# A change to a kernel

A Trainium2 kernel in Tile for eight cores. Each change is traced through the code before it is run; then its result is given, and at the end why.

## The inputs

From the reference program:

~~~python
kernel_name = 'mk_conv_attn_hybrid_d2_conv_nchw128_340f67'
~~~

The reference program's inputs, by name, type and shape, before any split over the cores:

~~~text
x: bfloat16 [8, 128, 64, 64]
L0_conv_W_in: bfloat16 [128, 512]
L0_conv_conv_w: bfloat16 [256, 2]
L0_conv_conv_b: bfloat16 [256]
L0_conv_W_x: bfloat16 [256, 40]
L0_conv_W_dt: bfloat16 [8, 256]
L0_conv_b_dt: bfloat16 [256]
L0_conv_A_log: bfloat16 [256, 16]
L0_conv_D: bfloat16 [256]
L0_conv_W_out: bfloat16 [256, 128]
L0_conv_gn_gamma: bfloat16 [128]
L0_conv_gn_beta: bfloat16 [128]
L1_attn_W1: bfloat16 [256, 16]
L1_attn_b1: bfloat16 [16]
L1_attn_w2: bfloat16 [16, 1]
L1_attn_b2: bfloat16 [1]
L1_ffn_gate_w: bfloat16 [64, 128]
L1_ffn_gate_b: bfloat16 [64]
L1_ffn_weight1: bfloat16 [64, 129, 512]
L1_ffn_weight2: bfloat16 [64, 513, 128]
~~~

## The kernel

This version passes the check below. Parts that the changes do not touch are left out, as marked.

~~~python
import numpy as np
import concourse.bass as bass
import concourse.tile as tile
from concourse import mybir
from concourse.libnrt import PhysicalAddress, get_dma_mask_from_physical, logical_to_physical_core_id
from concourse.kernels.custom_comms.mesh import (
    tile_mesh_alltoall_device,
)
BF = mybir.dt.bfloat16
F32 = mybir.dt.float32
ALU = mybir.AluOpType
AF = mybir.ActivationFunctionType
# ... lines 13 to 32 left out
class _Act:
# ... lines 34 to 38 left out
    def _after(self, ins, first):
        info = mybir.DependencyInfo(mybir.DependencyClass.NoSync, mybir.DependencyReason.DATA)
        self.tc.add_manual_dep(ins.ins, first.ins.name, info, reason="act table order")
    def activation(self, *args, **kw):
        i = self.sc.activation(*args, **kw)
        if self.load is not None:
            self._after(i, self.load)
        self.since.append(i)
        return i
    def table(self, name):
        load = self.sc.preload_act_table_set(name)
        for i in self.since:
            self._after(load, i)
        if self.load is not None and not self.since:
            self._after(load, self.load)
        self.load, self.since = load, []
def kernel(tc: tile.TileContext, ins: dict, outs: list) -> None:
    nc = tc.nc
    V, G, T = nc.vector, nc.gpsimd, nc.tensor
    S = _Act(tc)
# ... lines 59 to 66 left out
    with tc.tile_pool(name="outer", bufs=1) as op:
# ... lines 68 to 93 left out
        S.dma_start(out=ident[:], in_=ident_d[:, :])
        S.dma_start(out=grp[:], in_=grp_d[:, :])
        G.dma_start(out=identb[:], in_=ident_d[:, :])
        G.dma_start(out=upper[:], in_=upper_d[:, :])
# ... lines 98 to 100 left out
        with (
            tc.tile_pool(name="mam", bufs=1) as mp,
            tc.tile_pool(name="mw", bufs=2) as mw,
            tc.tile_pool(name="mw3", bufs=3) as mw3,
            tc.tile_pool(name="bcp", bufs=5) as bcp,
            tc.tile_pool(name="tmpp", bufs=1) as tmpp,
        ):
# ... lines 108 to 120 left out
            sz = mp.tile([128, 2, 2, 2048], BF, name="sz")
# ... lines 122 to 129 left out
            for i, k in enumerate(("L0_conv_conv_b", "L0_conv_b_dt", "L0_conv_D")):
                for h in range(2):
                    G.dma_start(out=smallb[:, 2 * i + h : 2 * i + h + 1], in_=col(ins[k][128 * h : 128 * (h + 1)]))
            G.dma_start(out=smallb[:, 6:7], in_=col(ins["L0_conv_gn_gamma"][:]))
            G.dma_start(out=smallb[:, 7:8], in_=col(ins["L0_conv_gn_beta"][:]))
# ... lines 135 to 138 left out
            V.tensor_scalar(bdt30[:], small[:, 2:4], -1.0, 30.0, op0=ALU.mult, op1=ALU.add)
            V.memset(c30[:], 30.0)
            bm30 = mp.tile([128, 2], F32, name="bm30")
            V.tensor_scalar(bm30[:], small[:, 2:4], -30.0, None, op0=ALU.add)
# ... lines 143 to 149 left out
            G.dma_start(out=sgn[:], in_=signs_d[:, :])
# ... lines 151 to 156 left out
            d0 = {
                "dt": mw.tile([128, 2, 2, 512], F32, name="dt"),
                "dts": mw.tile([128, 2, 512], F32, name="dts"),
                "u": mw.tile([128, 2, 2, 512], BF, name="u"),
            }
            tmp0 = [tmpp.tile([128, 2, 512], F32, name="sptmp"), mw.tile([128, 2, 512], F32, name="yg")]
            S.table("silu_and_others")
            with tc.tile_pool(name="pps", bufs=4, space=bass.MemoryType.PSUM) as pps:
                for half in range(2):
# ... lines 166 to 183 left out
                    if half == 0:
                        for h in range(2):
# ... lines 186 to 188 left out
                            V.tensor_scalar(d0["dt"][:, h, :, :], ps[:], small[:, 2 + h : 3 + h], None, op0=ALU.add)
                            V.tensor_scalar(tmp0[h][:], ps[:], small[:, 2 + h : 3 + h], 30.0, op0=ALU.add, op1=ALU.min)
                for p in range(2):
                    for h in range(2):
                        for half in range(2):
# ... lines 194 to 197 left out
                            S.activation(sz[:, h, p, 1024 * half : 1024 * half + 1024], ps[:], AF.Silu)
# ... lines 199 to 209 left out
                gq = mw.tile([128, 8, 128], F32, name="yg")
# ... lines 211 to 222 left out
                V.tensor_reduce(gn[:], gq[:], axis=mybir.AxisListType.X, op=ALU.add)
# ... lines 224 to 228 left out
            S.table("natural_log_exp_and_others")
            S.activation(aneg[:], alogb[:], AF.Exp)
            V.tensor_scalar(aneg[:], aneg[:], -1.0, None, op0=ALU.mult)
            with (
                tc.tile_pool(name="psq", bufs=4, space=bass.MemoryType.PSUM) as psq,
                tc.tile_pool(name="psy", bufs=1, space=bass.MemoryType.PSUM) as psy,
            ):
                ch = {}
                it = {}
                def bcast(ap):
                    return ap.unsqueeze(1).to_broadcast([128, 2, 512])
                def prep_mm(c, h, p):
                    d = ch.setdefault(c, {})
                    ks = slice(512 * c, 512 * c + 512)
                    if "dt" not in d:
                        d["dt"] = mw.tile([128, 2, 2, 512], F32, name="dt")
                        d["dts"] = mw.tile([128, 2, 512], F32, name="dts")
                        d["u"] = mw.tile([128, 2, 2, 512], BF, name="u")
                    if p == 0:
                        d["tmp"] = tmpp.tile([128, 2, 512], F32, name="sptmp")
                    tmp = d["tmp"]
                    ps = psq.tile([128, 512], F32, name="q")
                    T.matmul(ps[:], wdt[:, 128 * h : 128 * h + 128], xd[0:8, p, ks], start=True, stop=True)
                    S.activation(d["dt"][:, h, p, :], ps[:], AF.Relu, bias=bm30[:, h : h + 1])
                    S.activation(tmp[:, p, :], ps[:], AF.Relu, scale=-1.0, bias=bdt30[:, h : h + 1])
                def prep_act(c, h):
                    tmp = ch[c]["tmp"]
                    S.activation(tmp[:], tmp[:], AF.Exp, scale=-1.0, bias=c30[:])
# ... lines 257 to 263 stand in the diff
                def prep_dts(c, h):
                    d = ch[c]
                    G.tensor_tensor(d["dts"][:, h, :], d["dt"][:, h, 0, :], d["dt"][:, h, 1, :], op=ALU.add)
                def prep_cb1(c):
                    d = ch[c]
                    ks = slice(512 * c, 512 * c + 512)
                    bc16 = mw.tile([16, 2, 512], BF, name="bc16")
                    for z in range(2):
# ... lines 272 to 297 stand in the diff
                    d = it[i] = {}
                    d["bc"] = bc = bcp.tile([128, 2, 2, 512], BF, name="bc")
                    for z in range(2):
                        nc.sync.dma_start(out=bc[:, z, :, :], in_=bc_dram[16 * z + n : 16 * z + n + 1, :, ks].partition_broadcast(128))
                def exps(i):
                    c, n = divmod(i, 16)
                    d, k = it[i], ch[c]
                    d["P"] = mw3.tile([128, 2, 512], F32, name="P")
                    d["a"] = mw3.tile([128, 2, 2, 512], BF, name="a")
                    for h in range(2):
                        S.activation(d["a"][:, h, :, :], k["dt"][:, h, :, :], AF.Exp, scale=aneg[:, h, n : n + 1])
                        S.activation(d["P"][:, h, :], k["dts"][:, h, :], AF.Exp, scale=aneg[:, h, n : n + 1])
                def b_even(i):
                    d, k = it[i], ch[i // 16]
                    d["be"] = mw3.tile([128, 2, 512], BF, name="be")
                    V.tensor_tensor(d["be"][:], k["u"][:, :, 0, :], bcast(d["bc"][:, 0, 0, :]), op=ALU.mult)
                def b_odd(i):
                    d, k = it[i], ch[i // 16]
                    d["bo"] = mw3.tile([128, 2, 512], BF, name="bo")
                    G.tensor_tensor(d["bo"][:], k["u"][:, :, 1, :], bcast(d["bc"][:, 0, 1, :]), op=ALU.mult)
                def m_op(i):
                    d = it[i]
                    d["m"] = mw.tile([128, 2, 512], BF, name="m")
                    V.tensor_tensor(d["m"][:], d["a"][:, :, 1, :], d["be"][:], op=ALU.mult)
                def q_mm(i):
                    d = it[i]
                    d["q"] = [psq.tile([128, 512], F32, name="q") for _ in range(2)]
# ... lines 325 to 328 left out
                def h_init(i):
                    c, n = divmod(i, 16)
                    d = it[i]
                    d["H"] = H = mw3.tile([128, 2, 514], BF, name="H")
                    if c == 0:
                        G.memset(H[:, :, 0:1], 0.0)
                    else:
                        S.copy(H[:, :, 0:1], st[:, n, :].unsqueeze(2))
                def scan(i, h):
                    c, n = divmod(i, 16)
                    d = it[i]
                    V.tensor_tensor_scan(d["H"][:, h, 1:513], d["P"][:, h, :], d["q"][h][:], 0.0 if c == 0 else st[:, n, h : h + 1], op0=ALU.mult, op1=ALU.add)
                def st_copy(i):
                    c, n = divmod(i, 16)
                    if c < 3:
                        S.copy(st[:, n, :].unsqueeze(2), it[i]["H"][:, :, 512:513])
                def ca_op(i):
                    d = it[i]
                    d["ca"] = mw.tile([128, 2, 512], BF, name="ca")
                    V.tensor_tensor(d["ca"][:], d["a"][:, :, 0, :], bcast(d["bc"][:, 1, 0, :]), op=ALU.mult)
                def ge_op(i):
                    d = it[i]
                    d["ge"] = mw.tile([128, 2, 512], BF, name="ge")
                    V.tensor_tensor(d["ge"][:], d["ca"][:], d["H"][:, :, 0:512], op=ALU.mult)
# ... lines 353 to 359 stand in the diff
                    d, k = it[i], ch[c]
                    if n == 0:
                        k["ye"] = psy.tile([128, 2, 512], F32, name="ye")
                        k["yo"] = psy.tile([128, 2, 512], F32, name="yo")
                        for h in range(2):
                            T.matmul(k["ye"][:, h, :], diagd[:, h, :], xh[:, h, 0, ks], start=True, stop=False)
                            T.matmul(k["ye"][:, h, :], identb[:], k["wcb"][:, h, :], start=False, stop=False)
                            T.matmul(k["yo"][:, h, :], diagd[:, h, :], xh[:, h, 1, ks], start=True, stop=False)
                    for h in range(2):
                        T.matmul(k["ye"][:, h, :], identb[:], d["ge"][:, h, :], start=False, stop=(n == 15))
                    for h in range(2):
                        T.matmul(k["yo"][:, h, :], identb[:], d["go"][:, h, :], start=False, stop=(n == 15))
                    del it[i]
                def gate_act(c):
                    k = ch[c]
                    k["yg"] = mw.tile([128, 2, 2, 512], BF, name="yg")
                    for p, y in enumerate(("ye", "yo")):
                        S.activation(k["yg"][:, :, p, :], k[y][:], AF.Copy)
                def gate_mul(c):
                    k = ch[c]
                    ks = slice(512 * c, 512 * c + 512)
                    for p in range(2):
                        V.tensor_tensor(k["yg"][:, :, p, :], k["yg"][:, :, p, :], sz[:, :, p, ks], op=ALU.mult)
                def proj(c, p):
                    k = ch[c]
                    ps = psq.tile([128, 512], F32, name="q")
                    for h in range(2):
                        T.matmul(ps[:], wout[:, h, :], k["yg"][:, h, p, :], start=(h == 0), stop=(h == 1))
                    ov = o_sb[:, 1024 * c : 1024 * c + 1024].rearrange("c (k p) -> c p k", p=2)
                    j = 2 * c + p
                    S.activation(ov[:, p, :], ps[:], AF.Identity, accum_out=gstat[:, 0, j : j + 1])
                    sq = mw.tile([128, 512], BF, name="sq")
                    S.activation(sq[:], ps[:], AF.Square, accum_out=gstat[:, 1, j : j + 1])
                ch[0] = d0
                for h in range(2):
                    S.activation(tmp0[h][:], tmp0[h][:], AF.Exp)
                    S.activation(tmp0[h][:], tmp0[h][:], AF.Ln, bias=1.0)
                    d0["tmp"] = tmp0[h]
                    V.tensor_tensor(d0["dt"][:, h, :, :], d0["dt"][:, h, :, :], tmp0[h][:], op=ALU.max)
# ... lines 399 to 405 stand in the diff
                gnv = gn[:].rearrange("p (i z) -> p i z", z=2)
                V.tensor_tensor(gb1[:], gb1[:], gnv[:, :, 0], op=ALU.add)
                V.tensor_tensor(gb1[:], gb1[:], gnv[:, :, 1], op=ALU.add)
                V.tensor_scalar(gb1[:], gb1[:], SAFE, None, op0=ALU.is_gt)
                V.tensor_reduce(gcol[:, 0:1], gb1[:], axis=mybir.AxisListType.X, op=ALU.max)
                V.memset(gcol[:, 1:2], 1.0)
                ps = psq.tile([128, 512], F32, name="q")
                T.matmul(ps[0:1, 0:1], gcol[:, 0:1], gcol[:, 1:2], start=True, stop=True)
                V.tensor_copy(flag[:], ps[0:1, 0:1])
                for i in range(4):
                    load(i)
                E = mybir.EngineType
                with tc.manual_schedule(engines={E.PE, E.DVE, E.Pool, E.Activation}):
                    for i in range(2):
                        exps(i)
                        b_even(i)
                        b_odd(i)
                    m_op(0)
# ... lines 424 to 430 stand in the diff
                            pieces = prep_pieces(c + 1)
                        if i + 4 < 64:
                            load(i + 4)
                        if n == 1 and c > 0:
                            gate_act(c - 1)
                        scan(i, 0)
                        if i + 1 < 64:
                            h_init(i + 1)
                            m_op(i + 1)
                            q_mm(i + 1)
                        scan(i, 1)
                        ge_op(i)
                        if i + 2 < 64:
                            b_odd(i + 2)
                            exps(i + 2)
                        st_copy(i)
                        go_op(i)
                        if i + 1 < 64:
                            ca_op(i + 1)
                        if i + 2 < 64:
                            b_even(i + 2)
                        if i > 0:
# ... lines 453 to 467 stand in the diff
            lg = tp.tile([64, L], F32, name="lg")
            cand = tp.tile([64, 64], F32, name="cand")
            ncm = tp.tile([64, 8], F32, name="ncm")
            csum = tp.tile([64, 8], F32, name="csum")
            xln2 = tp.tile([128, 32, 128], BF, name="xln2")
            fw1 = tp.tile([128, 8, 512], BF, name="fw1")
            fw1b = tp.tile([8, 512], BF, name="fw1b")
            fw2 = tp.tile([128, 8, 4, 128], BF, name="fw2")
            fw2b = tp.tile([8, 128], BF, name="fw2b")
            sel8 = tp.tile([8, 8, 8], BF, name="sel8")
            Eall = tp.tile([64, L], BF, name="Eall")
            top = tp.tile([64, 8], F32, name="top")
            gm = tp.tile([64, 4], F32, name="gm")
            sc8 = tp.tile([64, 8], F32, name="sc8")
            al8 = tp.tile([64, 8], F32, name="al8")
            dg = tp.tile([64, 8, 64], BF, name="dg")
            def topk_scalars(act):
                V.max(top[:], cand[:])
                V.tensor_scalar(gm[:, 0:1], top[:, 0:1], -1.0, None, op0=ALU.mult)
                act.activation(sc8[:], ncm[:], AF.Exp, scale=-1.0, bias=gm[:, 0:1])
                V.scalar_tensor_tensor(al8[:], sc8[:], 1.0, csum[:], op0=ALU.mult, op1=ALU.mult, accum_out=gm[:, 1:2])
                V.reciprocal(gm[:, 2:3], gm[:, 1:2])
                V.tensor_scalar(al8[:], sc8[:], gm[:, 2:3], None, op0=ALU.mult)
                for c in range(8):
                    V.tensor_scalar(dg[:, c, :], identb[0:64, 0:64], al8[:, c : c + 1], None, op0=ALU.mult)
# ... lines 493 to 498 stand in the diff
                with (
                    tc.tile_pool(name="aw1", bufs=1) as aw1,
                    tc.tile_pool(name="aw", bufs=2) as aw,
                    tc.tile_pool(name="aw3", bufs=3) as aw3,
                    tc.tile_pool(name="aps", bufs=3, space=bass.MemoryType.PSUM) as dps,
                    tc.tile_pool(name="aps1", bufs=1, space=bass.MemoryType.PSUM) as nps,
                ):
                    nc.sync.dma_start(out=fw1[:], in_=ins["L1_ffn_weight1"][:, 0:128, :].rearrange("e d h -> d e h"))
                    nc.sync.dma_start(out=fw1b[:], in_=ins["L1_ffn_weight1"][:, 128, :])
                    for e in range(8):
# ... lines 509 to 514 stand in the diff
                    T.matmul(ps[:, 0:2], grp[:], gs[:], start=True, stop=True)
                    V.tensor_copy(gsc[:, 0:2], ps[:, 0:2])
# ... lines 517 to 525 stand in the diff
                    for lo_, hi_ in ((0, 512), (512, 1024), (1024, 2048), (2048, 3072), (3072, 4096)):
                        S.activation(o_sb[:, lo_:hi_], o_sb[:, lo_:hi_], AF.Silu, scale=gsc[:, 5:6], bias=gsc[:, 7:8])
                    for i in range(8):
                        cs = slice(512 * i, 512 * i + 512)
                        (V if i < 2 else G).tensor_tensor(o_sb[:, cs], o_sb[:, cs], xt[:, 2 + 512 * i : 514 + 512 * i], op=ALU.add)
                    S.table("natural_log_exp_and_others")
                    fe, tl, un = {}, {}, {}
                    early = [True]
                    def scratch(shape, dt):
                        if early[0]:
                            return dps.tile(shape, dt, name="d")
                        return nps.tile(shape, dt, name="x")
                    def stats(src, mv):
                        st6 = aw1.tile([128, 4, 6], F32, name="st6")
                        for k in range(4):
                            V.bn_stats(st6[:, k, :], src[:, k, :])
# ... lines 542 to 550 stand in the diff
                        for k in range(4):
                            t0 = 512 * c + 128 * k
                            T.transpose(ps[:, k, :], o_sb[:, t0 : t0 + 128], ident[:])
                        V.tensor_copy(ttok[:, 4 * c : 4 * c + 4, :], ps[:])
                    def f_stat(c):
# ... lines 556 to 563 stand in the diff
                            V.tensor_scalar(xln[:, 4 * c + k, 0:128], ttok[:, 4 * c + k, :], mv[:, k, 0:1], mv[:, k, 2:3], op0=ALU.subtract, op1=ALU.mult)
                    def f_tr(c):
                        psb = scratch([128, 512], BF)
                        for k in range(4):
                            T.transpose(psb[:, 128 * k : 128 * k + 128], xln[:, 4 * c + k, 0:128], identb[:])
                        fe[c]["xlt"] = aw.tile([128, 512], BF, name="xlt")
                        V.tensor_copy(fe[c]["xlt"][:], psb[:])
                    def f_fg(c, z):
                        d = fe[c]
                        ps = scratch([128, 512], F32)
                        T.matmul(ps[0:16, :], w1t[:, z, :], d["xlt"][:], start=True, stop=True)
                        if z == 0:
                            d["f"] = aw.tile([16, 512], BF, name="f")
                            V.tensor_scalar(d["f"][:], ps[0:16, :], b1f[:], None, op0=ALU.add)
                            d["U"] = aw3.tile([128, 4, 512], BF, name="U")
                            d["UN"] = aw3.tile([128, 4, 512], BF, name="UN")
                        else:
                            d["g"] = aw.tile([16, 512], BF, name="g")
                            V.tensor_copy(d["g"][:], ps[0:16, :])
                    def x_mm(c, z, i):
                        ps = dps.tile([128, 512], F32, name="d")
                        fe[c]["x", z, i] = ps
                        T.matmul(ps[:], sgn[:, 128 * i : 128 * i + 128], fe[c]["g" if z else "f"][:], start=True, stop=True)
                    def x_act(c, z, i):
                        d = fe[c]
                        ps = d.pop(("x", z, i))
                        if z == 0:
                            S.activation(d["U"][:, i, :], ps[:], AF.Exp)
                            V.tensor_scalar(d["UN"][:, i, :], d["U"][:, i, :], coef[:, i : i + 1], None, op0=ALU.mult)
# ... lines 593 to 599 stand in the diff
                        rec = aw1.tile([128, 4], F32, name="rec")
                        V.tensor_scalar(rec[:], av[:, :, 128], 1e-10, None, op0=ALU.add)
                        V.reciprocal(rec[:], rec[:])
                        d["t2"] = t2 = aw.tile([128, 4, 128], F32, name="t2")
                        for k in range(4):
                            V.scalar_tensor_tensor(t2[:, k, :], av[:, k, 0:128], rec[:, k : k + 1], ttok[:, 4 * c + k, :], op0=ALU.mult, op1=ALU.add)
                    def t_stat(c):
# ... lines 607 to 614 stand in the diff
                        xf = aw1.tile([128, 4, 128], F32, name="xf")
                        for k in range(4):
                            V.tensor_scalar(xf[:, k, :], d["t2"][:, k, :], mv[:, k, 0:1], mv[:, k, 2:3], op0=ALU.subtract, op1=ALU.mult)
                        hi = xln2[:, 4 * c : 4 * c + 4, :]
                        d["lo"] = lo_ = aw1.tile([128, 4, 128], BF, name="lo")
                        eng = V if c == 7 else G
                        eng.tensor_copy(hi, xf[:])
                        eng.tensor_tensor(lo_[:], xf[:], hi, op=ALU.subtract)
                    def t_tr(c):
                        d = tl[c]
                        ps = scratch([128, 2, 4, 128], BF)
                        for k in range(4):
                            T.transpose(ps[:, 0, k, :], xln2[:, 4 * c + k, :], identb[:])
                        for k in range(4):
# ... lines 629 to 631 left out
                    def t_lg(c):
                        d = tl[c]
                        cs = slice(512 * c, 512 * c + 512)
                        ps = scratch([128, 512], F32)
                        for z in range(2):
                            T.matmul(ps[0:64, :], gwt[:], d["xt"][:, z, :], start=(z == 0), stop=(z == 1))
                        V.tensor_scalar(lg[:, cs], ps[0:64, :], gb[:], None, op0=ALU.add)
                        V.max(cand[:, 8 * c : 8 * c + 8], lg[:, cs])
                        V.tensor_scalar(ncm[:, c : c + 1], cand[:, 8 * c : 8 * c + 1], -1.0, None, op0=ALU.mult)
                    def t_ex(c):
                        cs = slice(512 * c, 512 * c + 512)
                        S.activation(Eall[:, cs], lg[:, cs], AF.Exp, bias=ncm[:, c : c + 1], accum_out=csum[:, c : c + 1])
                    def t_t2t(c):
                        d = tl[c]
                        ps = scratch([128, 4, 128], F32)
                        for k in range(4):
# ... lines 648 to 654 stand in the diff
                        c, j = pairs[k]
                        return 128 * max(0, 2 * j - 4 * c)
                    def prod(dst, k, y, g, key):
                        c, j = pairs[k]
                        i0, jb, U = lo(k), 2 * j + y, fe[c][key]
                        for hf in range(2):
                            i = 2 * g + hf
                            T.matmul(dst[:, i0:512], Vt[:, i, 128 * jb : 128 * jb + 128], U[:, i, i0:512], start=(hf == 0), stop=(hf == 1))
                    def sc_d(k, yg):
                        w = un.setdefault((k, 0), {"d": [], "n": []})
                        d = dps.tile([128, 512], F32, name="d")
                        w["d"].append(d)
                        prod(d, k, yg // 2, yg % 2, "U")
                    def sc_n(k, y, g):
# ... lines 669 to 671 left out
                    def act_l(k):
                        w, i0 = un[k, 0], lo(k)
                        lnd = aw1.tile([128, 4, 512], F32, name="lnd")
                        for yg in range(4):
                            S.activation(lnd[:, yg, i0:512], w["d"][yg][:, i0:512], AF.Ln, scale=float(2.0**-50))
                        w["lnd"] = lnd
                    def act_r(k):
# ... lines 679 to 681 left out
                        S.activation(w["R"][:, :, i0:512], lnd[:, :, i0:512], AF.Exp, scale=-1.0)
                        w["T"] = aw.tile([128, 4, 512], BF, name="Tt")
                    def dve_t(k, y):
                        w, i0 = un[k, 0], lo(k)
                        for g in range(2):
                            yg = 2 * y + g
                            V.tensor_tensor(w["T"][:, yg, i0:512], w["n"][yg][:, i0:512], w["R"][:, yg, i0:512], op=ALU.mult)
                    def pool_s(k):
# ... lines 690 to 692 left out
                        G.tensor_tensor(w["s"][:, :, i0:512], tv[:, :, 0, i0:512], tv[:, :, 1, i0:512], op=ALU.add)
                    def act_e(k):
                        c, j = pairs[k]
                        w, i0 = un[k, 0], lo(k)
                        w["e"] = e = aw.tile([128, 2, 512], BF, name="e")
                        S.activation(e[:, :, i0:512], w["s"][:, :, i0:512], AF.Exp, scale=float(2.0**-50), bias=b2f[:])
                        for y in range(2):
                            m0 = 128 * (2 * j + y - 4 * c)
                            if m0 >= 0:
                                (G if k < npair - 2 else V).tensor_tensor(e[:, y, m0 : m0 + 128], e[:, y, m0 : m0 + 128], upper[:], op=ALU.mult)
                    def av_mm(k):
                        c, j = pairs[k]
                        if j == 0:
                            un[c] = {"av": nps.tile([128, 4, 256], F32, name="av")}
                        av, e = un[c]["av"], un[k, 0]["e"]
                        for y in range(2):
                            jb = 2 * j + y
                            for sb in range(max(0, jb - 4 * c), 4):
# ... lines 711 to 717 stand in the diff
                        cp = [chain_pieces(c) for c in range(3)]
                        cp[0][0]()
                        cp[1][0]()
# ... lines 721 to 734 stand in the diff
                        for x in cur_x:
                            x_mm(*x)
                        for x in cur_x:
                            xs.remove(x)
                        for k in range(npair + 3):
                            live, more = k < npair, k + 1 < npair
                            if live:
                                act_l(k)
                                for x in cur_x:
                                    x_act(*x)
                                act_r(k)
                                sc_n(k, 0, 0)
                                sc_n(k, 0, 1)
                            if more:
                                sc_d(k + 1, 0)
                            if tails:
                                tails.pop(0)()
# ... lines 752 to 765 left out
                                dve_t(k, 1)
                                pool_s(k)
                            cur_x = []
                            if more:
                                c1 = pairs[k + 1][0]
                                due = [x for x in xs if x[0] == c1 + 1]
                                steps = (c1 + 1) * (c1 + 2) - k - 2
                                ready = [x for x in xs if x[0] <= c1 + 2 and ("f" if x[1] == 0 else "g") in fe.get(x[0], {})]
                                n = max(-(-len(due) // max(steps, 1)), 1)
                                cur_x = ready[:n]
                                for x in cur_x:
                                    xs.remove(x)
                                    x_mm(*x)
# ... lines 779 to 786 stand in the diff
                        topk_scalars(S)
                bad = nc.values_load(flag[0:1, 0:1], min_val=0, max_val=128)
                with tc.If(bad > 0):
                    with (
                        tc.tile_pool(name="sw", bufs=1) as sw,
                        tc.tile_pool(name="swp", bufs=1, space=bass.MemoryType.PSUM) as swp,
                    ):
                        A = nc.scalar
                        oh = sw.tile([16, 16, 128], BF, name="oh")
                        w2row = sw.tile([128, 16], BF, name="w2row")
                        w2v = sw.tile([128, 16], F32, name="w2v")
                        fb = sw.tile([128, 16, 128], F32, name="fb")
                        acc = sw.tile([128, 129], F32, name="acc")
# ... lines 800 to 808 left out
                        def one(jb, diag):
# ... lines 810 to 821 left out
                            V.tensor_reduce(sc[:], th[:].rearrange("p a i -> p i a"), axis=mybir.AxisListType.X, op=ALU.add)
                            ex = sw.tile([128, 128], BF, name="ex")
                            A.activation(ex[:], sc[:], AF.Exp, bias=b2f[:])
# ... lines 825 to 828 left out
                            V.tensor_tensor(acc[:], acc[:], pa[:], op=ALU.add)
                        with tc.For_i(0, 32, 1) as ib:
# ... lines 831 to 837 left out
                            V.tensor_scalar(ff[:], pf[:], b1f[:], None, op0=ALU.add)
# ... lines 839 to 851 left out
                            V.tensor_scalar(rec[:], acc[:, 128:129], 1e-10, None, op0=ALU.add)
                            V.reciprocal(rec[:], rec[:])
                            t2 = sw.tile([128, 128], F32, name="t2")
                            V.scalar_tensor_tensor(t2[:], acc[:, 0:128], rec[:], ttok[:, bass.ds(ib, 1), :].rearrange("p o c -> p (o c)"), op0=ALU.mult, op1=ALU.add)
                            st6 = sw.tile([128, 6], F32, name="st6")
                            mv = sw.tile([128, 4], F32, name="mv")
                            V.bn_stats(st6[:], t2[:])
                            V.bn_aggr(mv[:, 0:2], st6[:])
                            V.tensor_scalar(mv[:, 2:3], mv[:, 1:2], 1e-5, None, op0=ALU.add)
                            A.activation(mv[:, 2:3], mv[:, 2:3], AF.Ln)
                            A.activation(mv[:, 2:3], mv[:, 2:3], AF.Exp, scale=-0.5)
                            xf = sw.tile([128, 128], F32, name="xf")
                            V.tensor_scalar(xf[:], t2[:], mv[:, 0:1], mv[:, 2:3], op0=ALU.subtract, op1=ALU.mult)
# ... lines 865 to 872 left out
                            V.tensor_scalar(lg[:, bass.ds(ib * 128, 128)], pl[:], gb[:], None, op0=ALU.add)
# ... lines 874 to 877 left out
                        S2.table("natural_log_exp_and_others")
                        for c in range(8):
# ... lines 880 to 882 left out
                            S2.activation(Eall[:, cs], lg[:, cs], AF.Exp, bias=ncm[:, c : c + 1], accum_out=csum[:, c : c + 1])
                        topk_scalars(S2)
            with (
                tc.tile_pool(name="ffn", bufs=1) as fp,
                tc.tile_pool(name="ffw", bufs=2) as fw,
                tc.tile_pool(name="fps", bufs=1, space=bass.MemoryType.PSUM) as fps,
            ):
# ... lines 890 to 897 left out
                for c in range(8):
# ... lines 899 to 904 left out
                    S.activation(pselT[:, 4 * c : 4 * c + 4, :], psb[:], AF.Copy)
                    for b in range(4 * c, 4 * c + 4):
                        T.matmul(pp[:], xln2[:, b, :], pselT[:, b, :], start=(b == 0), stop=(b == 31))
                S.table("gelu_and_others")
# ... lines 909 to 927 left out
                for c in range(8):
                    if c % 2:
                        S.activation(oe[:, c, :], psb[:], AF.Copy, scale=al8[:, c : c + 1])
# ... lines 931 to 934 left out
                for c in range(8):
# ... lines 936 to 938 left out
                    V.tensor_tensor(fin[:, cs], ps[:], o_sb[:, cs], op=ALU.add)
# ... lines 940 to 966 left out
~~~

## The check

Each version is built for the chip and then run in the instruction-level simulator with its race detector on. The run must end, and the outputs must be finite and agree with the reference within bounds. A version can fail by a data race, a semaphore race, a deadlock, NaN or inf, wrong values, a read of memory that it has not written, or a refusal by the build. The simulator fills memory that was never written with NaN and refuses most reads of bytes that still belong to an earlier tile. Tile gives a tile its slot at its first write; tiles of one tag take their slots in the order in which the code first writes them, while other ready work may be reordered; a deadlock over slots is found when the kernel is built.

## Change 1, to the kernel above

~~~diff
--- before.py
+++ after.py
@@ -257,7 +257,7 @@
                     S.activation(tmp[:], tmp[:], AF.Ln, bias=1.0)
                 def prep_add(c, h):
                     d = ch[c]
-                    (G if h else V).tensor_tensor(d["dt"][:, h, :, :], d["dt"][:, h, :, :], d["tmp"][:], op=ALU.add)
+                    V.tensor_tensor(d["dt"][:, h, :, :], d["dt"][:, h, :, :], d["tmp"][:], op=ALU.add)
                 def prep_u(c, h):
                     d = ch[c]
                     G.tensor_tensor(d["u"][:, h, :, :], d["dt"][:, h, :, :], xh[:, h, :, 512 * c : 512 * c + 512], op=ALU.mult)
@@ -272,26 +272,31 @@
                         nc.sync.dma_start(out=bc16[:, z, :], in_=bc_dram[16 * z : 16 * z + 16, 0, ks])
                     d["cbp"] = cbp = mw.tile([16, 512], BF, name="cbp")
                     G.tensor_tensor(cbp[:], bc16[:, 0, :], bc16[:, 1, :], op=ALU.mult)
-                def prep_cb2(c):
+                def prep_cbm(c):
                     d = ch[c]
-                    ps = psq.tile([128, 512], F32, name="q")
+                    d["cbq"] = ps = psq.tile([128, 512], F32, name="q")
                     T.matmul(ps[:], ones16[:], d["cbp"][:], start=True, stop=True)
-                    d["wcb"] = wcb = mw.tile([128, 2, 512], BF, name="wcb")
-                    for h in range(2):
-                        V.tensor_tensor(wcb[:, h, :], ps[:], d["u"][:, h, 0, :], op=ALU.mult)
+                def prep_cbc(c):
+                    d = ch[c]
+                    d["cbs"] = mw.tile([128, 512], BF, name="sq")
+                    S.activation(d["cbs"][:], d.pop("cbq")[:], AF.Copy)
+                def prep_wcb(c):
+                    d = ch[c]
+                    d["wcb"] = mw.tile([128, 2, 512], BF, name="wcb")
+                    V.tensor_tensor(d["wcb"][:], d["u"][:, :, 0, :], bcast(d["cbs"][:]), op=ALU.mult)
                 def prep_pieces(c):
-                    return [
-                        lambda: (prep_mm(c, 0, 0), prep_cb1(c)),
-                        lambda: prep_mm(c, 0, 1),
-                        lambda: prep_act(c, 0),
-                        lambda: (prep_add(c, 0), prep_mm(c, 1, 0)),
-                        lambda: (prep_u(c, 0), prep_mm(c, 1, 1)),
-                        lambda: (prep_dts(c, 0), prep_act(c, 1)),
-                        lambda: prep_add(c, 1),
-                        lambda: prep_u(c, 1),
-                        lambda: prep_dts(c, 1),
-                        lambda: prep_cb2(c),
-                    ]
+                    return {
+                        0: lambda: (prep_mm(c, 0, 0), prep_cb1(c)),
+                        2: lambda: prep_mm(c, 0, 1),
+                        3: lambda: prep_act(c, 0),
+                        4: lambda: (prep_add(c, 0), prep_mm(c, 1, 0), prep_u(c, 0)),
+                        6: lambda: (prep_mm(c, 1, 1), prep_dts(c, 0)),
+                        7: lambda: prep_act(c, 1),
+                        8: lambda: (prep_add(c, 1), prep_u(c, 1)),
+                        9: lambda: prep_cbm(c),
+                        10: lambda: (prep_cbc(c), prep_dts(c, 1)),
+                        12: lambda: prep_wcb(c),
+                    }
                 def load(i):
                     c, n = divmod(i, 16)
                     ks = slice(512 * c, 512 * c + 512)
@@ -353,7 +358,7 @@
                 def go_op(i):
                     d = it[i]
                     d["go"] = mw.tile([128, 2, 512], BF, name="go")
-                    G.tensor_tensor(d["go"][:], d["H"][:, :, 1:513], bcast(d["bc"][:, 1, 1, :]), op=ALU.mult)
+                    (G if i < 63 else V).tensor_tensor(d["go"][:], d["H"][:, :, 1:513], bcast(d["bc"][:, 1, 1, :]), op=ALU.mult)
                 def y_mm(i):
                     c, n = divmod(i, 16)
                     ks = slice(512 * c, 512 * c + 512)
@@ -399,7 +404,9 @@
                     (G if h else V).tensor_tensor(d0["u"][:, h, :, :], d0["dt"][:, h, :, :], xh[:, h, :, 0:512], op=ALU.mult)
                     V.tensor_tensor(d0["dts"][:, h, :], d0["dt"][:, h, 0, :], d0["dt"][:, h, 1, :], op=ALU.add)
                 prep_cb1(0)
-                prep_cb2(0)
+                prep_cbm(0)
+                prep_cbc(0)
+                prep_wcb(0)
                 V.tensor_scalar(gn[:], gn[:], 130.0, 1e-6, op0=ALU.mult, op1=ALU.add)
                 S.activation(gn[:], gn[:], AF.Ln)
                 S.activation(gn[:], gn[:], AF.Exp, scale=0.5)
@@ -424,7 +431,7 @@
                     ca_op(0)
                     h_init(0)
                     q_mm(0)
-                    pieces = []
+                    pieces = {}
                     for i in range(64):
                         c, n = divmod(i, 16)
                         if n == 0 and c < 3:
@@ -453,15 +460,19 @@
                             y_mm(i - 1)
                         if n == 1 and c > 0:
                             gate_mul(c - 1)
-                        if n == 2 and c > 0:
+                        if n == 3 and c > 0:
                             proj(c - 1, 0)
-                        if n == 3 and c > 0:
+                        if n == 5 and c > 0:
                             proj(c - 1, 1)
-                        if 3 <= n <= 12 and pieces:
-                            pieces.pop(0)()
+                        if n in pieces:
+                            pieces.pop(n)()
                     y_mm(63)
-                    gate_act(3)
-                    gate_mul(3)
+                    S.table("silu_and_others")
+                    k = ch[3]
+                    k["yg"] = mw.tile([128, 2, 2, 512], BF, name="yg")
+                    S.activation(k["yg"][:, :, 1, :], k["yo"][:], AF.Copy)
+                    V.tensor_tensor(k["yg"][:, :, 0, :], k["ye"][:], sz[:, :, 0, 1536:2048], op=ALU.mult)
+                    V.tensor_tensor(k["yg"][:, :, 1, :], k["yg"][:, :, 1, :], sz[:, :, 1, 1536:2048], op=ALU.mult)
                     proj(3, 0)
                     proj(3, 1)
         with tc.tile_pool(name="tailp", bufs=1) as tp:
@@ -493,6 +504,7 @@
             with tc.tile_pool(name="attb", bufs=1) as bp:
                 gs = bp.tile([128, 2], F32, name="gs")
                 gsc = bp.tile([128, 8], F32, name="gsc")
+                nhalf = bp.tile([128, 4], F32, name="nhalf")
                 Vt = bp.tile([128, 4, L], BF, name="Vt")
                 xln = bp.tile([128, 32, 130], BF, name="xln")
                 ttok = bp.tile([128, 32, 128], F32, name="ttok")
@@ -509,6 +521,7 @@
                         nc.sync.dma_start(out=fw2[:, e, :, :], in_=ins["L1_ffn_weight2"][e, 0:512, :].rearrange("(c p) o -> p c o", p=128))
                     nc.sync.dma_start(out=fw2b[:], in_=ins["L1_ffn_weight2"][:, 512, :])
                     V.tensor_copy(sel8[:], identb[0:8, 0:8].unsqueeze(2).to_broadcast([8, 8, 8]))
+                    G.memset(nhalf[:], -0.5)
                     G.memset(xln[:, :, 128:129], 1.0)
                     V.tensor_reduce(gs[:], gstat[:, :, 0:8], axis=mybir.AxisListType.X, op=ALU.add)
                     ps = nps.tile([128, 512], F32, name="x")
@@ -517,9 +530,7 @@
                     V.tensor_tensor(gsc[:, 2:3], gsc[:, 0:1], gsc[:, 0:1], op=ALU.mult)
                     V.tensor_tensor(gsc[:, 3:4], gsc[:, 1:2], gsc[:, 2:3], op=ALU.subtract)
                     V.tensor_scalar(gsc[:, 3:4], gsc[:, 3:4], 1e-5, None, op0=ALU.add)
-                    S.activation(gsc[:, 4:5], gsc[:, 3:4], AF.Ln)
-                    S.activation(gsc[:, 4:5], gsc[:, 4:5], AF.Exp, scale=-0.5)
-                    S.table("silu_and_others")
+                    G.tensor_tensor(gsc[:, 4:5], gsc[:, 3:4], nhalf[:, 0:1], op=ALU.pow)
                     V.tensor_tensor(gsc[:, 5:6], gsc[:, 4:5], gam[:, 0:1], op=ALU.mult)
                     V.tensor_tensor(gsc[:, 6:7], gsc[:, 0:1], gsc[:, 5:6], op=ALU.mult)
                     V.tensor_tensor(gsc[:, 7:8], gam[:, 1:2], gsc[:, 6:7], op=ALU.subtract)
@@ -542,9 +553,7 @@
                         for k in range(4):
                             V.bn_aggr(mv[:, k, 0:2], st6[:, k, :])
                         V.tensor_scalar(mv[:, :, 2], mv[:, :, 1], 1e-5, None, op0=ALU.add)
-                    def rstd(mv):
-                        S.activation(mv[:, :, 2], mv[:, :, 2], AF.Ln)
-                        S.activation(mv[:, :, 2], mv[:, :, 2], AF.Exp, scale=-0.5)
+                        G.tensor_tensor(mv[:, :, 2], mv[:, :, 2], nhalf[:], op=ALU.pow)
                     def f_tok(c):
                         fe[c] = {}
                         ps = scratch([128, 4, 128], F32)
@@ -556,8 +565,6 @@
                         d = fe[c]
                         d["mv"] = aw.tile([128, 4, 4], F32, name="mv")
                         stats(ttok[:, 4 * c : 4 * c + 4, :], d["mv"])
-                    def f_rstd(c):
-                        rstd(fe[c]["mv"])
                     def f_xln(c):
                         mv = fe[c]["mv"]
                         for k in range(4):
@@ -593,7 +600,7 @@
                         else:
                             S.activation(Vt[:, i, 512 * c : 512 * c + 512], ps[:], AF.Exp)
                     def chain_pieces(c):
-                        return [lambda f=f: f(c) for f in (f_tok, f_stat, f_rstd, f_xln, f_tr, lambda c: f_fg(c, 1), lambda c: f_fg(c, 0))]
+                        return [lambda f=f: f(c) for f in (f_tok, f_stat, f_xln, f_tr, lambda c: f_fg(c, 1), lambda c: f_fg(c, 0))]
                     def t_t2(c):
                         d = tl[c] = {}
                         av = un[c]["av"]
@@ -607,8 +614,6 @@
                         d = tl[c]
                         d["mv"] = aw1.tile([128, 4, 4], F32, name="mv2")
                         stats(d["t2"][:], d["mv"])
-                    def t_rstd(c):
-                        rstd(tl[c]["mv"])
                     def t_xf(c):
                         d = tl[c]
                         mv = d["mv"]
@@ -648,7 +653,7 @@
                             T.transpose(ps[:, k, :], d["t2"][:, k, :], ident[:])
                         V.tensor_copy(o_sb[:, 512 * c : 512 * c + 512], ps[:].rearrange("p a b -> p (a b)"))
                     def tail_pieces(c):
-                        return [lambda f=f: f(c) for f in ((t_stat, t_rstd, t_xf, t_t2t, t_tr, t_lg, t_ex) if c < 7 else (t_stat, t_rstd, t_xf, t_tr, t_lg, t_ex, t_t2t))]
+                        return [lambda f=f: f(c) for f in ((t_stat, t_xf, t_t2t, t_tr, t_lg, t_ex) if c < 7 else (t_stat, t_xf, t_tr, t_lg, t_ex, t_t2t))]
                     pairs = [(c, j) for c in range(8) for j in range(2 * c + 2)]
                     npair = len(pairs)
                     def lo(k):
@@ -711,7 +716,7 @@
                                 T.matmul(av[:, sb, 0:129], e[:, y, 128 * sb : 128 * sb + 128], xln[:, jb, 0:129], start=(jb == 0 and sb % 2 == 0), stop=(jb == 4 * c + sb), skip_group_check=True)
                         del un[k, 0]
                     tails = []
-                    chains = [(c, f) for c in range(3, 8) for f in chain_pieces(c)]
+                    chains = [[f] for c in range(3, 8) for f in chain_pieces(c)]
                     xs = [(c, z, i) for c in range(1, 8) for z in (1, 0) for i in range(4)]
                     E = mybir.EngineType
                     with tc.manual_schedule(engines={E.PE, E.DVE, E.Pool, E.Activation}):
@@ -721,14 +726,13 @@
                         for f in cp[0][1:]:
                             f()
                         early[0] = False
-                        rest = cp[1][1:] + cp[2]
+                        rest = cp[1][1:]
                         for z in (1, 0):
                             for i in range(4):
                                 x_mm(0, z, i)
                                 x_act(0, z, i)
-                                for _ in range(2 if len(rest) > 3 else 1):
-                                    if rest:
-                                        rest.pop(0)()
+                                if (z, i) in ((1, 0), (1, 1), (1, 3), (0, 1), (0, 3)):
+                                    rest.pop(0)()
                         for yg in range(4):
                             sc_d(0, yg)
                         cur_x = [(1, 1, i) for i in range(4)]
@@ -779,8 +783,11 @@
                             if 0 <= k - 3 < npair and pairs[k - 3][1] == 2 * pairs[k - 3][0] + 1:
                                 t_t2(pairs[k - 3][0])
                                 tails.extend(tail_pieces(pairs[k - 3][0]))
-                            if chains:
-                                chains.pop(0)[1]()
+                            if k < 3:
+                                for f in cp[2][2 * k : 2 * k + 2]:
+                                    f()
+                            elif chains:
+                                chains.pop(0)[0]()
                         early[0] = True
                         while tails:
                             tails.pop(0)()
~~~

### Trace

1. The diff, hunk by hunk.
- `prep_add`: both halves on V.
- `prep_cb2` splits into `prep_cbm` (PSUM tag "q"), `prep_cbc` (ACT copy to tag "sq") and `prep_wcb` (V). The pieces become a dict keyed by n.
- `go_op`: V for i = 63.
- Prologue calls: the three new functions replace `prep_cb2(0)`.
- Main loop: `proj` moves to n = 3 and 5, and pieces pop by n. The last gate is written inline, with the Silu table loaded before it.
- `nhalf` [128,4] F32 is added to pool `bp`, with a G memset. The Ln/Exp rstd becomes `G.tensor_tensor(..., op=ALU.pow)` in `gsc` and `stats`; `rstd`, `f_rstd` and `t_rstd` go.
- Chains have 6 pieces, tails 6. `cp[2]` moves into k = 0..2, and the other chains start at k = 3.

2. Pieces dict. At n = 0, c < 3, `pieces = prep_pieces(c + 1)`; key 0 pops at the end of the same trip, the last at n = 12. The lambdas bind the function's own c. Is anything needed before it is made? Chunk c+1 is first used at n = 14 by `b_odd(i + 2)`, `exps(i + 2)` and `b_even(i + 2)`. By then u is complete (n = 4, 8), dt (n = 8) and dts (n = 6, 10). wcb (n = 12) is read by the first `y_mm` of the next chunk. All are earlier.

3. Earlier writes at n = 0: does dt(c+1) overwrite dt(c-1) too soon? Tag "dt" has 2 slots. The last `exps` of chunk c-1 is issued at i = 16c-3, and ACT issues dt(c+1)'s first Relu at i = 16c. The slot is free by then; u and dts are written later still. `bc16` comes in the code behind `load(i + 4)`, which needs bc(i-1), last read by `go_op(i-1)` and used up one trip before. No wait points forward.

4. Tag "sptmp" has one slot. At n = 4, `prep_add(c, 0)` reads the old tmp before `prep_mm(c, 1, 0)` rebinds `d["tmp"]`. ACT's write waits for V's read, which itself waits for `prep_act` at n = 3. n = 6, 7, 8 then fill, transform and add the second half. The order is consistent, and moving h = 1 to V adds only a V operand pair in SBUF at partition 0.

5. Tag "q" has 4 slots. cbq lives from the end of n = 9 to the end of n = 10. Can `q_mm(11)` starve? Before it, q(10) holds two and cbq one. One slot is free, and `scan(10, 0)`, ahead in V's order, frees another. `scan(10, 1)` needs only q(10)[1], already made. Then `prep_cbc` frees cbq before `q_mm(12)`. For `prep_mm` and `proj`, the ACT reader sits in the same piece. No cycle there.

6. Tag "sq": cbs is [128,512] BF, the tag's existing size. It is written at n = 10 and read at n = 12; the next `proj` write comes at n = 3 of the next chunk, with two slots. `bcast(d["cbs"][:])` gives [128,2,512], matching `u[:, :, 0, :]`. Rounding cb to bf16 adds about 0.4 percent before a product that is stored in bf16 anyway, so a small change.

7. Last gate. ACT reads yo while V reads ye; each is 4096 bytes, hence two banks of its own, so no shared bank. V takes one PSUM input and one SBUF input and writes SBUF, which is legal. Both halves of yg are written before `proj(3, *)`. `go_op(63)` on V follows `ge_op(63)` and `scan(63, 1)`, and its inputs are SBUF.

8. Table: are Copy, Identity and Square served by the Silu set? The Trainium skill's ScalarE page says cheap functions such as copy and identity appear in every set; for Square it states only the cheapest precision budget. The Silu passes later depend on this load, since `self.load` persists, and the Ln/Exp that stood between are gone. The old reload leaves with them, so no Ln or Exp runs under Silu tables before `S.table("natural_log_exp_and_others")`.

9. pow on G. Operands are F32 SBUF of equal shape: `gsc[:, 3:4]` with `nhalf[:, 0:1]`, and `mv[:, :, 2]` [128,4] with `nhalf[:]`. G touches no PSUM. `nhalf` is memset before either reader, and the base is variance plus 1e-5, positive. The Trainium skill does not say whether G's tensor_tensor has pow; nothing printed rejects it. The V consumers, `f_xln` and `t_xf`, are later pieces, with Tile's dependencies.

10. Chain prologue. `rest = cp[1][1:]` has 5 pieces (stat, xln, tr, fg1, fg0), and five (z, i) pairs pop exactly five. So fe[1] has g and f before `cur_x = [(1, 1, i) ...]`. `cp[2][2 * k : 2 * k + 2]` covers 0..5 over k = 0..2.

11. Are the x products of chunk 2 late?
- k = 0: due is the 4 of (1, 0); f is ready, n = 4.
- k = 1 and 2: chunk 2 has no g when `ready` is formed, so cur_x is empty.
- k = 3: c1 = 1, steps = 6 - 3 - 2 = 1, due = 8, and all 8 are ready.

They are acted on at k = 4. `sc_d(6)`, the first reader for c = 2, comes at k = 5. In time.

12. Can 8 `x_mm` deadlock on 3 slots of "d"? PE blocks on the fourth until ACT frees one. ACT's next work is `act_l(4)`, whose matmuls precede, then the `x_act` Exps. Those write Vt and U(2), the third of three U slots. V may be stuck at f_tok(3)'s copy behind PE, but no ACT Exp here waits for V. The kernel already queues 4 `sc_d` and 4 `x_mm` before `act_l(0)` by the same handoff. No cycle.

13. Later chunks. Chain c = 3 runs k = 3..8: g is ready for k = 8 (steps 2, n = 4), f for k = 9 (n = 4), acted on at k = 10, needed by `sc_d(12)` at k = 11. c = 4 finishes at k = 14 against 20, c = 7 at k = 32 against 56. f(4) at k = 14 reuses f(2), whose `x_mm` ran at k = 3. Each holds.

14. Weighing: no printed line gives a fault that must be met. The riskiest access is the eight-deep `x_mm` burst at k = 3, closed by ACT's `x_act` Exps needing nothing later than those matmuls. The remaining doubts are pow on G and Square under the Silu set, neither contradicted by a printed line. The forecast is a pass.

Verdict before the run: it passes the check (chance of passing: 82 in 100).

### Result

The version passed the check.

## Why change 1 passed

A near version was refused by the build:

~~~text
AssertionError: tensor_scalar on nc.gpsimd: op0=add and op1=pow must each be one of bypass, add, subtract, mult, max, min, is_equal, is_gt, is_ge, is_le, is_lt, the Pool engine's TENSOR_SCALAR op set (neuron-cc: NCC_IXCG966 "Instruction engine check failed (Pool)"; a bit-vector op pair is a Vector-engine-only form there, NCC_IBIR766). not_equal and the bit-vector ops run on nc.vector.tensor_scalar; divide, pow, mod and abs_max on neither engine's tensor_scalar
~~~

From that version to this one:

~~~diff
--- before.py
+++ after.py
@@ -505,4 +505,5 @@
                 gs = bp.tile([128, 2], F32, name="gs")
                 gsc = bp.tile([128, 8], F32, name="gsc")
+                nhalf = bp.tile([128, 4], F32, name="nhalf")
                 Vt = bp.tile([128, 4, L], BF, name="Vt")
                 xln = bp.tile([128, 32, 130], BF, name="xln")
@@ -521,4 +522,5 @@
                     nc.sync.dma_start(out=fw2b[:], in_=ins["L1_ffn_weight2"][:, 512, :])
                     V.tensor_copy(sel8[:], identb[0:8, 0:8].unsqueeze(2).to_broadcast([8, 8, 8]))
+                    G.memset(nhalf[:], -0.5)
                     G.memset(xln[:, :, 128:129], 1.0)
                     V.tensor_reduce(gs[:], gstat[:, :, 0:8], axis=mybir.AxisListType.X, op=ALU.add)
@@ -528,5 +530,6 @@
                     V.tensor_tensor(gsc[:, 2:3], gsc[:, 0:1], gsc[:, 0:1], op=ALU.mult)
                     V.tensor_tensor(gsc[:, 3:4], gsc[:, 1:2], gsc[:, 2:3], op=ALU.subtract)
-                    G.tensor_scalar(gsc[:, 4:5], gsc[:, 3:4], 1e-5, -0.5, op0=ALU.add, op1=ALU.pow)
+                    V.tensor_scalar(gsc[:, 3:4], gsc[:, 3:4], 1e-5, None, op0=ALU.add)
+                    G.tensor_tensor(gsc[:, 4:5], gsc[:, 3:4], nhalf[:, 0:1], op=ALU.pow)
                     V.tensor_tensor(gsc[:, 5:6], gsc[:, 4:5], gam[:, 0:1], op=ALU.mult)
                     V.tensor_tensor(gsc[:, 6:7], gsc[:, 0:1], gsc[:, 5:6], op=ALU.mult)
@@ -550,5 +553,6 @@
                         for k in range(4):
                             V.bn_aggr(mv[:, k, 0:2], st6[:, k, :])
-                        G.tensor_scalar(mv[:, :, 2], mv[:, :, 1], 1e-5, -0.5, op0=ALU.add, op1=ALU.pow)
+                        V.tensor_scalar(mv[:, :, 2], mv[:, :, 1], 1e-5, None, op0=ALU.add)
+                        G.tensor_tensor(mv[:, :, 2], mv[:, :, 2], nhalf[:], op=ALU.pow)
                     def f_tok(c):
                         fe[c] = {}
~~~

The change could most easily have broken at the new reciprocal square root, because it asks the Pool engine for a power. The near version wrote `G.tensor_scalar(mv[:, :, 2], mv[:, :, 1], 1e-5, -0.5, op0=ALU.add, op1=ALU.pow)`, and the same form for `gsc[:, 4:5]`. The build refused it: the message limits Pool's `tensor_scalar` to a listed op set without pow, and says pow runs on neither engine's `tensor_scalar`. That rule comes from the message, not from a skill page.

This version adds 1e-5 with `V.tensor_scalar(..., op0=ALU.add)` and takes the power with `G.tensor_tensor(..., op=ALU.pow)`, an instruction form the message does not restrict. Its second operand is a real tensor, `nhalf`, filled by `G.memset(nhalf[:], -0.5)` before both readers; its shapes match, [128,1] for `gsc` and [128,4] for `mv[:, :, 2]`. All operands are SBUF, so Pool touches no PSUM, and the base is a variance plus 1e-5.

The reordered pieces hold too: `prep_wcb` at key 12 precedes the next chunk's first `y_mm`, and `prep_cbc` at key 10 frees its "q" slot before `q_mm(12)`.

The trace in hindsight. The forecast was right. Step 9 carries the deciding point: it checked the operands, shapes, memory and the writer of `nhalf`, and left open whether Pool's `tensor_tensor` takes pow. The result settles that the build and simulator accept it; it was not run on a chip.

Step 12 is inexact in "PE blocks on the fourth until ACT frees one": the four `sc_d(4, ...)` tiles come before the burst in the same three "d" slots, so PE can already block before the fourth `x_mm`. Its claim that the matmuls of `act_l(4)` precede holds: `act_l(4)` indexes four entries of `w["d"]`, and the printed lines between the burst and `act_l(4)` call no `sc_d`. Steps 11 and 13 take the first reader from the printed `sc_d(k + 1, 0)`.

To carry over. When a fused scalar form is moved to Pool, check each op against that instruction's own op set; where the power is rewritten as a tensor-tensor op, check that the exponent tensor is written before its first reader and matches in shape.
